# A change to a kernel

A Trainium2 kernel in Tile. Each change is traced through the code before it is run; then its result is given, and at the end why.

## The inputs

The reference program's inputs, by name, type and shape:

~~~text
x: float32 [4, 1024, 256]
ctx_1024: float32 [4, 77, 256]
_lenS2: int32 [4]
L0_attn_ln_w: float32 [256]
L0_attn_ln_b: float32 [256]
L0_attn_Wq: float32 [256, 256]
L0_attn_Wk: float32 [256, 256]
L0_attn_Wv: float32 [256, 512]
L0_attn_conv_q: float32 [256, 4]
L0_attn_conv_k: float32 [256, 4]
L0_attn_conv_v: float32 [512, 4]
L0_attn_Wb: float32 [256, 4]
L0_attn_Wa: float32 [256, 4]
L0_attn_A_log: float32 [4]
L0_attn_dt_bias: float32 [4]
L0_attn_Wg: float32 [256, 512]
L0_attn_norm_w: float32 [128]
L0_attn_Wo: float32 [512, 256]
L0_xattn_Wq: float32 [256, 1024]
L0_xattn_Wk: float32 [256, 1024]
L0_xattn_Wv: float32 [256, 1024]
L0_xattn_Wo: float32 [1024, 256]
L0_xattn_q_norm_w: float32 [64]
L0_xattn_k_norm_w: float32 [64]
L0_ffn_router_w: float32 [8, 256]
L0_ffn_gate_w: float32 [8, 256, 512]
L0_ffn_gate_b: float32 [8, 512]
L0_ffn_up_w: float32 [8, 256, 512]
L0_ffn_up_b: float32 [8, 512]
L0_ffn_down_w: float32 [8, 512, 256]
L0_ffn_down_b: float32 [8, 256]
~~~

## The kernel

This version passes the check below. Parts that the changes do not touch are left out, as marked.

~~~python
from contextlib import ExitStack
from itertools import chain
import numpy as np
import concourse.bass as bass
import concourse.tile as tile
from concourse import mybir
from concourse._compat import with_exitstack
F32 = mybir.dt.float32
I32 = mybir.dt.int32
AF = mybir.ActivationFunctionType
ALU = mybir.AluOpType
AX = mybir.AxisListType
PSUM = bass.MemoryType.PSUM
P = 128
B, T, D = 4, 1024, 256
NS = T // P
KC = D // P
H, HK, HV = 4, 64, 128
DV = H * HV
NCH = (2 * D + DV) // P
NQK = 2 * D // P
KCONV = 4
HALO = KCONV - 1
XH, XD, SC = 16, 64, 77
XC = XH * XD // P
NE, FF = 8, 512
FC = FF // P
EPS = 1e-5
Q = 32
NQ = P // Q
NT = (2 * B * T + NE * (P - 1)) // P
STRIDE = B * T + P
NROW = NE * STRIDE + NE * P
EW = 2 * KC * FF + FC * D
B_G, B_U, B_D = 0, NE * FF, 2 * NE * FF
C_LNW, C_LNB = 0, KC
C_CONV = 2 * KC
C_XQ = C_CONV + NCH * KCONV
C_XK = C_XQ + 1
C_GB = C_XK + 1
C_UB = C_GB + NE * FC
NCOLS = C_UB + NE * FC
R_ALOG, R_DT, R_NW = 0, H, 2 * H
NROWS = 2 * H + HV
K_ID, K_LE, K_GT, K_NGE, K_ONE = range(5)
NSQ = 5
N_POS, N_PART, N_HEAD = 0, SC, SC + 1
N_LT = N_HEAD + 2
N_FREE = N_LT + NE * NE
N_STEP = N_FREE + NE
N_UNIT = N_STEP + max(NT, B * T // P)
NNARROW = N_UNIT + Q * Q // 2
# ... lines 53 to 74 left out
def kernel_body(ctx: ExitStack, tc: tile.TileContext, a: dict, out: bass.AP):
    nc = tc.nc
    mm = nc.tensor.matmul
    def bc(ap, shape):
        return ap.to_broadcast(shape)
    const = ctx.enter_context(tc.tile_pool(name="const", bufs=1))
    ps_pool = ctx.enter_context(tc.tile_pool(name="ps", bufs=8, space=PSUM))
    def bank(name):
        return ps_pool.tile([P, 512], F32, tag="bank", name=name)
    sq = const.tile([P, NSQ, P], F32, name="sq")
    nc.sync.dma_start(out=sq, in_=a["consts"])
    nw = const.tile([P, N_UNIT], F32, name="nw")
    nc.sync.dma_start(out=nw, in_=a["narrow"][:, 0:N_UNIT])
    cols = const.tile([P, NCOLS], F32, name="cols")
    nc.sync.dma_start(out=cols, in_=a["cols"])
    rows = const.tile([P, NROWS], F32, name="rows")
    nc.sync.dma_start(out=rows, in_=a["rows"])
    ident, le, gt, nge, ones = (sq[:, n, :] for n in (K_ID, K_LE, K_GT, K_NGE, K_ONE))
    rw = const.tile([P, KC, NE], F32, name="rw")
    nc.scalar.dma_start(out=rw, in_=a["rwT"].rearrange("(c p) e -> p c e", p=P))
    nhalf = const.tile([P, XH], F32, name="nhalf")
    nc.gpsimd.memset(nhalf, -0.5)
    phalf = const.tile([P, B], F32, name="phalf")
# ... lines 98 to 100 left out
    bd = tc.dram_tile([2 * NE * FC, P], F32, name="bd")
    pbr = bank("pbr")
    nc.tensor.transpose(pbr[0 : 2 * NE * FC, 0:P], cols[:, C_GB:NCOLS], ident)
    br = const.tile([2 * NE * FC, P], F32, name="br")
    nc.vector.tensor_copy(br, pbr[0 : 2 * NE * FC, 0:P])
    nc.sync.dma_start(out=bd, in_=br)
    zero = const.tile([P, 1, D], F32, name="zero")
# ... lines 108 to 113 left out
    xd = tc.dram_tile([NS * B * P, D], F32, name="xd")
    def tokens(i, src=None):
        if src is None:
            return xd[i * B * P : (i + 1) * B * P, :].rearrange("(b p) d -> p b d", b=B)
        return src[:, i * P : (i + 1) * P, :].rearrange("b p d -> p b d")
    def rsqrt(pool, src, n, eps, scale, name):
        r = pool.tile([P, n], F32, tag=name, name=name, bufs=4)
        nc.vector.tensor_scalar(r, src, scale, eps, ALU.mult, ALU.add)
        nc.gpsimd.tensor_tensor(r, r, nhalf[:, :n], ALU.pow)
        return r
    def layernorm(pool, dst, src, name):
        st = pool.tile([P, 6], F32, tag=f"st{name}", name=f"st{name}", bufs=4)
        mv = pool.tile([P, 2], F32, tag=f"mv{name}", name=f"mv{name}", bufs=4)
        nc.vector.bn_stats(st, src)
        nc.vector.bn_aggr(mv, st)
        r = rsqrt(pool, mv[:, 1:2], 1, EPS, 1.0, f"rs{name}")
        nc.vector.tensor_scalar(dst, src, mv[:, 0:1], r, ALU.subtract, ALU.mult)
    def interleave(*gens):
        gens = list(gens)
        while gens:
            for g in list(gens):
                if next(g, gens) is gens:
                    gens.remove(g)
    scan_scope, proj_scope = ExitStack(), ExitStack()
    wp = scan_scope.enter_context(tc.tile_pool(name="dw", bufs=1))
    wk = scan_scope.enter_context(tc.tile_pool(name="dwk", bufs=2))
    slab = scan_scope.enter_context(tc.tile_pool(name="dslab", bufs=3))
    pj = proj_scope.enter_context(tc.tile_pool(name="pj", bufs=1, side="right"))
    wqkv = pj.tile([P, KC, NCH * P], F32, name="wqkv")
    wba = pj.tile([P, KC, 2 * H], F32, name="wba")
    off = 0
# ... lines 145 to 150 left out
    wg = wp.tile([P, KC, DV], F32, name="wg")
    nc.scalar.dma_start(out=wg, in_=a["L0_attn_Wg"].rearrange("(c p) n -> p c n", p=P))
    wo = wp.tile([P, H, D], F32, name="wo")
# ... lines 154 to 156 left out
    nwc = wp.tile([P, 1], F32, name="nwc")
# ... lines 158 to 161 left out
    nega = pj.tile([P, H], F32, name="nega")
# ... lines 163 to 165 left out
    for b in range(B):
        s = wp.tile([P, 2, 2 * HV], F32, tag=f"state{b}", name=f"state{b}")
        nc.gpsimd.memset(s, 0.0)
        state.append(s)
    before = []
# ... lines 171 to 191 left out
    def project(i, made):
        made["x"] = xi = slab.tile([P, B, D], F32, tag="xi", name="xi", bufs=3)
        nc.sync.dma_start(out=xi, in_=tokens(i, a["x"]))
        nT = slab.tile([P, KC, B, HALO + P], F32, tag="nT", name="nT")
# ... lines 196 to 201 left out
        for b in range(B):
            n = pj.tile([P, D], F32, tag="nrm", name="nrm", bufs=4)
# ... lines 204 to 232 left out
        def small(name):
            return slab.tile([P, B, H], F32, tag=name, name=name)
# ... lines 235 to 245 left out
        nc.scalar.activation(u, u, AF.Exp, scale=-1.0)
# ... lines 247 to 268 left out
        ex = slab.tile([P, 3, B, H], F32, tag="ex", name="ex")
        nc.scalar.activation(ex.rearrange("p n b h -> p (n b h)"), pd[:, 0 : 3 * B * H], AF.Exp)
        el = slab.tile([P, B, 2], F32, tag="el", name="el")
# ... lines 272 to 275 left out
        qw = slab.tile([P, B, 2, H], F32, tag="qw", name="qw")
        nc.vector.tensor_copy(qw[:, :, 0, :], ex[:, 0])
        nc.vector.tensor_scalar_mul(qw[:, :, 1, :], ex[:, 0], -1.0)
        kq = [slab.tile([P, 2, B, P], F32, tag=f"kq{r}", name="kq", bufs=3) for r in range(2)]
        pss = bank("pss")
        for r in range(2):
            for n in range(2):
                yield from convolve(kq[r][:, n], (1 - n) * 2 + r, nT)
                sqr = wk.tile([P, B, P], F32, tag="sqr", name="sqr", bufs=3)
# ... lines 285 to 305 left out
    def values(made):
        made["v"] = v = [slab.tile([P, B, P], F32, tag=f"v{c}", name="v", bufs=2) for c in range(H)]
        for c in range(H):
            yield from convolve(v[c], NQK + c, made["nT"])
    def work(name, shape, **kw):
        return wk.tile(shape, F32, tag=name, name=name, **kw)
# ... lines 312 to 319 left out
        mm(pe, lhsT=gt, rhs=ee[:, :, 1, :], start=True, stop=True)
# ... lines 321 to 348 left out
    def blocks(i, made):
        n = NQ * B * H
        mine = slice((i % 2) * n, (i % 2 + 1) * n)
        def diagonal(x, j):
            return x[j * Q : (j + 1) * Q, :, j * Q : (j + 1) * Q]
        def kept(x, j):
            r0 = (i % 2) * n + j * B * H
            return x[r0 : r0 + B * H, :].rearrange("h (s t) -> s h t", s=Q)
        for j in range(NQ):
            nc.sync.dma_start(out=kept(ab, j), in_=diagonal(made["bp"][:, 0], j))
        am = slab.tile([P, Q, Q], F32, tag="am", name="am", bufs=1)
        for half in range(2):
# ... lines 361 to 363 left out
        ut = slab.tile([P, Q // 2, Q], F32, tag="ut", name="ut", bufs=1)
        pr = slab.tile([P, Q // 2, Q], F32, tag="pr", name="pr", bufs=1)
# ... lines 366 to 377 left out
        for half in range(2):
# ... lines 379 to 437 left out
    def scan(i, b, made):
        tt, bp = made["tt"][:, b * H : (b + 1) * H], made["bp"][:, 1, b * H : (b + 1) * H]
        nT, kq = made["nT"], made["kq"]
        pt = bank("ptok")
# ... lines 442 to 488 left out
        py = bank("py")
# ... lines 490 to 546 left out
        so = slab.tile([P, H], F32, tag="so", name="so", bufs=4)
# ... lines 548 to 552 left out
        for kc in range(KC):
# ... lines 554 to 572 left out
        px = bank("px")
# ... lines 574 to 582 left out
    for j in range(2):
        tt = wp.tile([P, B * H, P], F32, tag=f"tt{j}", name=f"tt{j}")
        nc.gpsimd.memset(tt, 0.0)
        tts.append(tt)
    def prepared(i):
        made[i]["bp"] = slab.tile([P, 2, B * H, P], F32, tag="bp", name="bp", bufs=2)
        made[i]["tt"] = tts[i % 2]
        gens = [prepare(i, b, made[i]) for b in range(B)]
        interleave(*(chain(*gens[n::2]) for n in range(2)))
        blocks(i, made[i])
    def inverted(i):
        gens = [invert(b, made[i]) for b in range(B)]
        interleave(*(chain(*gens[n::2]) for n in range(2)))
    def scans(i):
        return [
            chain(scan(i, b, made[i]), scan(i, b + 1, made[i])) for b in range(0, B, 2)
        ]
    interleave(project(0, made[0]))
    prepared(0)
    interleave(values(made[0]), project(1, made[1]))
    inverted(0)
    for i in range(NS - 1):
        prepared(i + 1)
        ahead = [project(i + 2, made[i + 2])] if i + 2 < NS else []
        interleave(*scans(i), chain(values(made[i + 1]), *ahead))
        inverted(i + 1)
    proj_scope.close()
    xw_scope, xkv_scope = ExitStack(), ExitStack()
    xkv = xkv_scope.enter_context(tc.tile_pool(name="xkv", bufs=1, side="right"))
    xwk = xkv.tile([P, KC, XH * XD], F32, name="xwk")
    xwv = xkv.tile([P, KC, XH * XD], F32, name="xwv")
    def xload(w, n):
        nc.sync.dma_start(out=w, in_=a[f"L0_xattn_{n}"].rearrange("(c p) n -> p c n", p=P))
    xload(xwk, "Wk")
    xload(xwv, "Wv")
    interleave(*scans(NS - 1))
    scan_scope.close()
    keep = ctx.enter_context(tc.tile_pool(name="keep", bufs=1))
    xw = xw_scope.enter_context(tc.tile_pool(name="xw", bufs=1))
    xwq = xw.tile([P, KC, XH * XD], F32, name="xwq")
    xwo = xw.tile([P, XC, D], F32, name="xwo")
    xload(xwq, "Wq")
    xload(xwo, "Wo")
    xs = []
    for i in range(NS):
        xt = keep.tile([P, B, D], F32, tag=f"xs{i}", name=f"xs{i}")
        nc.sync.dma_start(out=xt, in_=tokens(i))
        xs.append(xt)
    x_scope = ExitStack()
    xk = x_scope.enter_context(tc.tile_pool(name="xk", bufs=1))
    xp = x_scope.enter_context(tc.tile_pool(name="xp", bufs=2))
    kbd = xk.tile([P, XC, B, 2 * SC], F32, name="kbd")
    nc.gpsimd.memset(kbd, 0.0)
    vs = xk.tile([SC, B, XH * XD], F32, name="vs")
    ctx_scope = ExitStack()
    cp = ctx_scope.enter_context(tc.tile_pool(name="cp", bufs=2))
    cx = cp.tile([SC, B, D], F32, name="cx", bufs=1)
    nc.sync.dma_start(out=cx, in_=a["ctx_1024"].rearrange("b s d -> s b d"))
    leni = cp.tile([P, B], I32, name="leni", bufs=1)
    nc.sync.dma_start(out=leni, in_=a["lens"])
    lens = xk.tile([P, B], F32, name="lens")
    nc.vector.tensor_copy(lens, leni)
    alive = xk.tile([SC, B], F32, name="alive")
    nc.vector.tensor_scalar(alive, lens[:SC], nw[:SC, N_PART : N_PART + 1], None, ALU.is_gt)
    bias = xk.tile([P, B, SC], F32, name="bias")
    for b in range(B):
        nc.vector.tensor_scalar(
            bias[:, b, :], nw[:, N_POS : N_POS + SC], lens[:, b : b + 1], -1e9, ALU.is_ge, ALU.mult
        )
    wqk = xk.tile([P, 1], F32, name="wqk")
    nc.vector.tensor_tensor(wqk, cols[:, C_XQ : C_XQ + 1], cols[:, C_XK : C_XK + 1], ALU.mult)
    cT = cp.tile([P, KC, B * SC], F32, name="cT", bufs=1)
    for c in range(KC):
        pt = bank("pc")
        for b in range(B):
            nc.tensor.transpose(
# ... lines 659 to 661 left out
    def context(b):
        def projected(w, j):
            ps = bank("pkv")
            for kc in range(KC):
                mm(
                    ps[:SC, :],
                    lhsT=cT[:, kc, b * SC : (b + 1) * SC],
                    rhs=w[:, kc, j * 512 : (j + 1) * 512],
                    start=kc == 0,
                    stop=kc == KC - 1,
                )
            return ps[:SC, :]
        for j in range(2):
            pv = projected(xwv, j)
            yield
            nc.scalar.copy(vs[:, b, j * 512 : (j + 1) * 512], pv)
        for j in range(2):
            pk = projected(xwk, j)
            yield
            pk3 = pk.rearrange("p (h d) -> p h d", d=XD)
            ksq = cp.tile([SC, XH // 2, XD], F32, tag="ksq", name="ksq")
            nc.scalar.activation(ksq, pk3, AF.Square)
            ks = cp.tile([SC, XH // 2], F32, tag="ks", name="ks")
            nc.vector.tensor_reduce(ks, ksq, AX.X, ALU.add)
            kr = cp.tile([SC, XH // 2], F32, tag="kr", name="kr")
            nc.vector.tensor_scalar(kr, ks, 1.0 / XD, EPS, ALU.mult, ALU.add)
            nc.gpsimd.tensor_tensor(kr, kr, nhalf[:SC, : XH // 2], ALU.pow)
            nc.gpsimd.tensor_scalar_mul(kr, kr, alive[:, b : b + 1])
            kn = cp.tile([SC, XH // 2, XD], F32, tag="kn", name="kn", bufs=4)
            nc.vector.tensor_tensor(kn, pk3, bc(kr.unsqueeze(2), [SC, XH // 2, XD]), ALU.mult)
            yield
            pt = bank("pkt")
            for c in range(4):
                nc.tensor.transpose(
                    pt[:, c * SC : (c + 1) * SC],
                    kn[:, 2 * c : 2 * c + 2, :].rearrange("p h d -> p (h d)"),
                    ident[:SC, :SC],
                )
            yield
            for q in range(2):
                r = slice(q * XD, (q + 1) * XD)
                nc.vector.tensor_scalar_mul(
                    kbd[r, 4 * j : 4 * j + 4, b, q * SC : (q + 1) * SC],
                    pt[r, 0 : 4 * SC].rearrange("p (c s) -> p c s", s=SC),
                    wqk[r],
                )
    interleave(*(context(b) for b in range(B)))
    ctx_scope.close()
    xkv_scope.close()
    xq = x_scope.enter_context(tc.tile_pool(name="xq", bufs=2))
    def queries(i, t):
        xT = xp.tile([P, KC, B * P], F32, tag="xT", name="xT", bufs=1)
        for c in range(KC):
            pt = bank("pxt")
            for b in range(B):
                nc.tensor.transpose(
                    pt[:, b * P : (b + 1) * P], xs[i][:, b, c * P : (c + 1) * P], ident
                )
            yield
            nc.scalar.copy(xT[:, c, :], pt)
        t["qT"] = qT = xq.tile([P, XC, B * P], F32, tag="qT", name="qT")
        pss = bank("pss")
        for c in range(XC):
            pp = bank("pq")
            for kc in range(KC):
                mm(
                    pp,
                    lhsT=xwq[:, kc, c * P : (c + 1) * P],
                    rhs=xT[:, kc, :],
                    start=kc == 0,
                    stop=kc == KC - 1,
                )
            yield
            nc.scalar.copy(qT[:, c, :], pp)
            qsq = xp.tile([P, B * P], F32, tag="qsq", name="qsq")
            nc.scalar.activation(qsq, pp, AF.Square)
            yield
            for b in range(B):
                mm(
                    pss[:, b * XH + 2 * c : b * XH + 2 * c + 2],
                    lhsT=qsq[:, b * P : (b + 1) * P],
                    rhs=nw[:, N_HEAD : N_HEAD + 2],
                    start=True,
                    stop=True,
                )
        ss = xp.tile([P, B, XH], F32, tag="qss", name="qss")
        nc.vector.tensor_copy(ss.rearrange("p b h -> p (b h)"), pss[:, 0 : B * XH])
        t["ss"] = ss
    def attend(i, b, t):
        rq = rsqrt(xp, t["ss"][:, b, :], XH, XD * EPS, 1.0, "rq")
        sc = xq.tile([P, XH, SC], F32, tag="sc", name="sc", bufs=4)
        for c0, n in ((0, 3), (3, 3), (6, 2)):
            ps = bank("psc")
            for c in range(c0, c0 + n):
                mm(
                    ps[:, (c - c0) * 2 * SC : (c - c0 + 1) * 2 * SC],
                    lhsT=t["qT"][:, c, b * P : (b + 1) * P],
                    rhs=kbd[:, c, b, :],
                    start=True,
                    stop=True,
                )
            yield
            nc.vector.tensor_tensor(
                sc[:, 2 * c0 : 2 * (c0 + n), :],
                ps[:, 0 : n * 2 * SC].rearrange("p (h s) -> p h s", s=SC),
                bc(rq[:, 2 * c0 : 2 * (c0 + n)].unsqueeze(2), [P, 2 * n, SC]),
                ALU.mult,
            )
        nc.gpsimd.tensor_tensor(sc, sc, bc(bias[:, b : b + 1, :], [P, XH, SC]), ALU.add)
        yield
        top = xp.tile([P, XH], F32, tag="top", name="top", bufs=4)
        nc.vector.tensor_reduce(top, sc, AX.X, ALU.max)
        nc.vector.tensor_tensor(sc, sc, bc(top.unsqueeze(2), [P, XH, SC]), ALU.subtract)
        nc.scalar.activation(sc, sc, AF.Exp)
        yield
        den = xp.tile([P, XH], F32, tag="den", name="den", bufs=4)
        nc.vector.tensor_reduce(den, sc, AX.X, ALU.add)
        nc.vector.reciprocal(den, den)
        nc.gpsimd.tensor_tensor(sc, sc, bc(den.unsqueeze(2), [P, XH, SC]), ALU.mult)
        yield
        oT = xp.tile([P, XC, P], F32, tag="oT", name="oT", bufs=4)
        for g in range(4):
            pt = bank("pat")
            for h in range(4):
                nc.tensor.transpose(pt[:SC, h * P : (h + 1) * P], sc[:, 4 * g + h, :], ident)
            yield
            aT = xp.tile([SC, 4, P], F32, tag="aT", name="aT", bufs=3)
            if g % 2:
                nc.scalar.copy(aT.rearrange("p h t -> p (h t)"), pt[:SC, :])
            else:
                nc.vector.tensor_copy(aT.rearrange("p h t -> p (h t)"), pt[:SC, :])
            po = bank("pav")
            for h in range(4):
                r = slice((h % 2) * XD, (h % 2 + 1) * XD)
                mm(
                    po[r, (h // 2) * P : (h // 2 + 1) * P],
                    lhsT=vs[:, b, (4 * g + h) * XD : (4 * g + h + 1) * XD],
                    rhs=aT[:, h, :],
                    start=True,
                    stop=True,
                )
            yield
            nc.scalar.copy(oT[:, 2 * g : 2 * g + 2, :].rearrange("p c t -> p (c t)"), po[:, 0 : 2 * P])
        px = bank("pxo")
        for c in range(XC):
            mm(px[:, 0:D], lhsT=oT[:, c, :], rhs=xwo[:, c, :], start=c == 0, stop=c == XC - 1)
        yield
        x2 = xp.tile([P, D], F32, tag="x2", name="x2")
        nc.vector.tensor_tensor(x2, xs[i][:, b, :], px[:, 0:D], ALU.add)
        layernorm(xp, xs[i][:, b, :], x2, "c")
    t = [{} for _ in range(NS)]
    interleave(queries(0, t[0]))
    for i in range(NS):
        ahead = [queries(i + 1, t[i + 1])] if i + 1 < NS else []
        interleave(*ahead, *(attend(i, b, t[i]) for b in range(B)))
    x_scope.close()
    xw_scope.close()
    ek = ctx.enter_context(tc.tile_pool(name="ek", bufs=1))
    r_scope = ExitStack()
    rp = r_scope.enter_context(tc.tile_pool(name="rp", bufs=1, side="right"))
    wall = ek.tile([P, NE * EW], F32, name="wall")
    for e in range(NE):
        for off, n, w in ((0, "gate_w", FF), (KC * FF, "up_w", FF), (2 * KC * FF, "down_w", D)):
            k = KC if w == FF else FC
            nc.sync.dma_start(
                out=wall[:, e * EW + off : e * EW + off + k * w].rearrange("p (c n) -> p c n", n=w),
                in_=a[f"L0_ffn_{n}"][e].rearrange("(c p) n -> p c n", p=P),
            )
    ball = ek.tile([P, B_D + NE * D], F32, name="ball")
    nc.scalar.dma_start(out=ball[:, 0:B_D].rearrange("p (n c) -> p n c", c=P), in_=bc(bd.rearrange("(o n) c -> o n c", o=1), [P, 2 * NE * FC, P]))
    nc.scalar.dma_start(out=ball[:, B_D:], in_=bc(a["L0_ffn_down_b"].rearrange("(o e) d -> o (e d)", o=1), [P, NE * D]))
    def tiles():
        def t(name, shape, dt=F32):
            return rp.tile(shape, dt, name=name)
        full = t("full", [P, NE, T * B // P])
        nt, upto = t("nt", [P, NE]), t("upto", [P, NE])
        steps = nw[:, N_STEP : N_STEP + T * B // P].unsqueeze(1)
        count = t("count", [P, NE])
        nc.vector.tensor_tensor(count, free, nw[:, N_FREE : N_FREE + NE], ALU.subtract)
        nc.vector.tensor_tensor(
            full, bc(count.unsqueeze(2), [P, NE, T * B // P]), bc(steps, [P, NE, T * B // P]), ALU.is_gt
        )
        nc.vector.tensor_reduce(nt, full, AX.X, ALU.add)
        sq8 = t("sq8", [P, NE, NE])
        lt = nw[:, N_LT : N_LT + NE * NE].rearrange("p (e j) -> p e j", e=NE)
        nc.vector.tensor_tensor(sq8, bc(nt.unsqueeze(1), [P, NE, NE]), lt, ALU.mult)
        nc.vector.tensor_reduce(upto, sq8, AX.X, ALU.add)
        nc.vector.tensor_tensor(upto, upto, nt, ALU.add)
        past = t("past", [P, NT, NE])
        number = bc(nw[:, N_STEP : N_STEP + NT].unsqueeze(2), [P, NT, NE])
        nc.vector.scalar_tensor_tensor(
            past, number, 1.0 / P, bc(upto.unsqueeze(1), [P, NT, NE]), ALU.mult, ALU.is_ge
        )
        ex_, row = t("tex", [P, NT]), t("trow", [P, NT])
        nc.vector.tensor_reduce(ex_, past, AX.X, ALU.add)
        nc.vector.tensor_tensor(past, past, bc(nt.unsqueeze(1), [P, NT, NE]), ALU.mult)
        nc.vector.tensor_reduce(row, past, AX.X, ALU.add)
        nc.vector.scalar_tensor_tensor(
            row, row, -1.0 * P, nw[:, N_STEP : N_STEP + NT], ALU.mult, ALU.add
        )
        nc.vector.scalar_tensor_tensor(row, ex_, 1.0 * STRIDE, row, ALU.mult, ALU.add)
        nc.vector.tensor_scalar_min(ex_, ex_, NE - 1.0)
        ei, ri = (ek.tile([P, NT], I32, name=n) for n in ("ei", "ri"))
        nc.vector.tensor_copy(ei, ex_)
        nc.vector.tensor_copy(ri, row)
        n = NS * B * 2
        flat = at.rearrange("p i b k -> p (i b k)")
        gap = t("gap", [P, n, NE])
        behind = nw[:, N_FREE : N_FREE + NE]
        nc.vector.tensor_scalar(nt, nt, 1.0 * P, -1.0 * STRIDE, ALU.mult, ALU.add)
        nc.vector.scalar_tensor_tensor(
            gap, bc(flat.unsqueeze(2), [P, n, NE]), -1.0 * STRIDE, bc(behind.unsqueeze(1), [P, n, NE]), ALU.add, ALU.is_gt
        )
        nc.vector.tensor_tensor(gap, gap, bc(nt.unsqueeze(1), [P, n, NE]), ALU.mult)
        moved = t("moved", [P, n])
        nc.vector.tensor_reduce(moved, gap, AX.X, ALU.add)
        nc.vector.tensor_tensor(flat, flat, moved, ALU.add)
        nc.vector.tensor_copy(found, at)
        return ei, ri
    slots, found = (ek.tile([P, NS, B, 2], I32, name=n) for n in ("slots", "found"))
    at = ek.tile([P, NS, B, 2], F32, name="at")
    share = ek.tile([P, NS, B, 2], F32, name="share")
    free = ek.tile([P, NE], F32, name="free")
    nc.vector.tensor_copy(free, nw[:, N_FREE : N_FREE + NE])
    def route(i):
        xT = rp.tile([P, KC, B * P], F32, tag="xT", name="xT3")
        for c in range(KC):
            pt = bank("pet")
            for b in range(B):
                nc.tensor.transpose(
                    pt[:, b * P : (b + 1) * P], xs[i][:, b, c * P : (c + 1) * P], ident
                )
            nc.scalar.copy(xT[:, c, :], pt)
        pr = bank("pr")
        lg = pr[:, 0 : B * NE].rearrange("p (b e) -> p b e", b=B)
        for b in range(B):
            for c in range(KC):
                mm(
                    lg[:, b, :],
                    lhsT=xT[:, c, b * P : (b + 1) * P],
                    rhs=rw[:, c, :],
                    start=c == 0,
                    stop=c == KC - 1,
                )
        pw = rp.tile([P, B, NE], F32, tag="pw", name="pw")
        red = rp.tile([P, B], F32, tag="red", name="red")
        def over(x):
            return bc(x.unsqueeze(2), [P, B, NE])
        nc.vector.tensor_reduce(red, lg, AX.X, ALU.max)
        nc.vector.tensor_tensor(pw, lg, over(red), ALU.subtract)
        nc.scalar.activation(pw, pw, AF.Exp)
        nc.vector.tensor_reduce(red, pw, AX.X, ALU.add)
        nc.vector.reciprocal(red, red)
        nc.vector.tensor_tensor(pw, pw, over(red), ALU.mult)
        big, same = (rp.tile([P, B, NE, NE], F32, tag=n, name=n) for n in ("big", "same"))
        pj_, pe_ = bc(pw.unsqueeze(2), [P, B, NE, NE]), bc(pw.unsqueeze(3), [P, B, NE, NE])
        lt = nw[:, N_LT : N_LT + NE * NE].rearrange("p (o e j) -> p o e j", o=1, e=NE)
# ... lines 919 to 922 left out
        rank = rp.tile([P, B, NE], F32, tag="rank", name="rank")
        nc.vector.tensor_reduce(rank, big, AX.X, ALU.add)
        sel = rp.tile([P, 3, B, NE], F32, tag="sel", name="sel")
# ... lines 926 to 928 left out
        got = rp.tile([P, B, 2, NE], F32, tag="got", name="got")
# ... lines 930 to 952 left out
        place = rp.tile([P, B, NE], F32, tag="place", name="place")
        nc.vector.tensor_tensor(
            place,
            pc[:, 0:n].rearrange("p (b e) -> p b e", b=B),
            bc(free.unsqueeze(1), [P, B, NE]),
            ALU.add,
        )
        nc.vector.tensor_tensor(free, free, pn[:, 0:NE], ALU.add)
        nc.vector.tensor_tensor(got, pair, bc(place.unsqueeze(2), [P, B, 2, NE]), ALU.mult)
        nc.vector.tensor_reduce(at[:, i], got, AX.X, ALU.add)
        nc.vector.tensor_copy(slots[:, i], at[:, i])
        for b in range(B):
            for k in range(2):
                ins = nc.gpsimd.indirect_dma_start(
                    out=xg,
                    out_offset=bass.IndirectOffsetOnAxis(ap=slots[:, i, b, k : k + 1], axis=0),
                    in_=xs[i][:, b, :],
# ... lines 970 to 972 left out
    def apart(ins, group):
        ins = getattr(ins, "ins", ins)
        tc.declare_no_dep(ins, group=group, reason="rows of its own")
        tc.add_to_no_dep_group(group, ins)
    for i in range(NS):
        route(i)
    ei, ri = tiles()
    behind = ek.tile([P, NE], I32, name="behind")
    nc.vector.tensor_scalar_add(free, free, 1.0)
    nc.vector.tensor_copy(behind, free)
    for e in range(NE):
        row = nc.values_load(
            behind[0:1, e : e + 1], engines=(mybir.EngineType.SP,), min_val=0, max_val=NROW - P,
            skip_runtime_bounds_check_because="within the expert's rows and the tile behind them",
        )
        apart(nc.sync.dma_start(out=xg[bass.ds(row, P), :], in_=zero[:, 0, :]), "scatter")
    r_scope.close()
    ep = ctx.enter_context(tc.tile_pool(name="ep", bufs=2))
    SP, PE, DVE = (mybir.EngineType.SP, mybir.EngineType.PE, mybir.EngineType.DVE)
    st = [{} for _ in range(NT)]
    def fetch(j):
        t = st[j]
        t["row"] = nc.values_load(
            ri[0:1, j : j + 1], engines=(SP,), min_val=0, max_val=NROW - P,
            skip_runtime_bounds_check_because="a row of its table",
        )
        t["x"] = ep.tile([P, D], F32, tag="mx", name="mx", bufs=4)
        nc.sync.dma_start(out=t["x"], in_=xg[bass.ds(t["row"], P), :])
    def turned(j):
        t = st[j]
        pt = bank("pmx")
        for c in range(KC):
            nc.tensor.transpose(pt[:, c * P : (c + 1) * P], t["x"][:, c * P : (c + 1) * P], ident)
        t["xT"] = ep.tile([P, KC, P], F32, tag="mxT", name="mxT", bufs=3)
        nc.scalar.copy(t["xT"].rearrange("p c n -> p (c n)"), pt[:, 0 : KC * P])
    def hidden(j):
# ... lines 1009 to 1014 left out
        for ps, off in ((pg, 0), (pu, KC * FF)):
# ... lines 1016 to 1023 left out
        sg = ep.tile([P, FF], F32, tag="sg", name="sge", bufs=2)
# ... lines 1025 to 1027 left out
        t["h"] = ep.tile([P, FF], F32, tag="mh", name="mh", bufs=2)
        nc.vector.tensor_tensor(t["h"], pu, sg, ALU.mult)
    def turn_h(j):
        t = st[j]
        pt = bank("pmh")
        for f in range(FC):
            nc.tensor.transpose(pt[:, f * P : (f + 1) * P], t["h"][:, f * P : (f + 1) * P], ident)
        t["hT"] = ep.tile([P, FC, P], F32, tag="mhT", name="mhT", bufs=2)
        nc.scalar.copy(t["hT"].rearrange("p c n -> p (c n)"), pt)
    def down(j):
        t = st[j]
        e = t["e"]
        px = bank("pdn")
        for f in range(FC):
            mm(
                px[:, 0:D],
                lhsT=t["hT"][:, f, :],
                rhs=wall[:, bass.ds(e * EW + 2 * KC * FF + f * D, D)],
                start=f == 0,
                stop=f == FC - 1,
            )
        y = ep.tile([P, D], F32, tag="my", name="my", bufs=3)
        nc.vector.tensor_tensor(y, px[:, 0:D], ball[:, bass.ds(e * D + B_D, D)], ALU.add)
        nc.sync.dma_start(out=yg[j * P : (j + 1) * P, :], in_=y)
    for j in range(-3, NT + 2):
        for step, ahead in ((fetch, 3), (hidden, 0), (turn_h, -1), (turned, 1), (down, -1)):
            if 0 <= j + ahead < NT:
                step(j + ahead)
    def combine(i):
        for b in range(B):
            x = xs[i][:, b, :]
            for k in range(2):
                g = ep.tile([P, D], F32, tag="part", name="part", bufs=4)
                nc.gpsimd.indirect_dma_start(
                    out=g,
                    out_offset=None,
                    in_=yg,
                    in_offset=bass.IndirectOffsetOnAxis(ap=found[:, i, b, k : k + 1], axis=0),
                )
                nc.vector.scalar_tensor_tensor(
                    x, g, share[:, i, b, k : k + 1], x, ALU.mult, ALU.add
                )
            layernorm(ep, x, x, "d")
        nc.sync.dma_start(out=out[:, i * P : (i + 1) * P, :].rearrange("b p d -> p b d"), in_=xs[i])
    for i in range(NS):
        combine(i)
_WHOLE = [
# ... lines 1075 to 1087 left out
    "L0_ffn_down_w",
    "L0_ffn_down_b",
]
def _laid_out(inputs):
    g = {k: np.asarray(v) for k, v in inputs.items()}
    def columns(v, n):
        return np.asarray(v).reshape(n, P).T
    conv = np.concatenate([g[f"L0_attn_conv_{n}"] for n in "qkv"], axis=0)
    cols = np.concatenate(
        [
# ... lines 1098 to 1100 left out
            np.tile(g["L0_xattn_q_norm_w"], P // XD).reshape(P, 1),
            np.tile(g["L0_xattn_k_norm_w"], P // XD).reshape(P, 1),
# ... lines 1103 to 1107 left out
    row = np.concatenate([g["L0_attn_A_log"], g["L0_attn_dt_bias"], g["L0_attn_norm_w"]])
    arrays = {k: g[k] for k in _WHOLE}
    arrays["cols"] = cols
    arrays["rows"] = np.tile(row[None, :], (P, 1))
    arrays["lens"] = np.tile(g["_lenS2"][None, :], (P, 1))
# ... lines 1113 to 1116 left out
def kernel(**inputs):
# ... lines 1118 to 1121 left out
    args = {
        k[3:]: nc.dram_tensor(k, v.shape, mybir.dt.from_np(v.dtype), kind="ExternalInput").ap()
        for k, v in arrays.items()
    }
    out = nc.dram_tensor("out_0", (B, T, D), F32, kind="ExternalOutput").ap()
# ... lines 1127 to 1131 left out
~~~

## The check

Each version is built for the chip and then run in the instruction-level simulator with its race detector on. The run must end, and the outputs must be finite and agree with the reference within bounds. A version can fail by a data race, a semaphore race, a deadlock, NaN or inf, wrong values, a read of memory that it has not written, or a refusal by the build. The simulator fills memory that was never written with NaN and refuses most reads of bytes that still belong to an earlier tile. Tile gives a tile its slot at its first write; tiles of one tag take their slots in the order in which the code first writes them, while other ready work may be reordered; a deadlock over slots is found when the kernel is built.

## Change 1, to the kernel above

~~~diff
--- before.py
+++ after.py
@@ -617,20 +617,21 @@
     xload(xwv, "Wv")
     interleave(*scans(NS - 1))
     scan_scope.close()
-    keep = ctx.enter_context(tc.tile_pool(name="keep", bufs=1))
+    ek = ctx.enter_context(tc.tile_pool(name="ek", bufs=1))
+    wall = ek.tile([P, NE * EW], F32, name="wall")
     xw = xw_scope.enter_context(tc.tile_pool(name="xw", bufs=1))
     xwq = xw.tile([P, KC, XH * XD], F32, name="xwq")
     xwo = xw.tile([P, XC, D], F32, name="xwo")
     xload(xwq, "Wq")
     xload(xwo, "Wo")
-    xs = []
-    for i in range(NS):
-        xt = keep.tile([P, B, D], F32, tag=f"xs{i}", name=f"xs{i}")
-        nc.sync.dma_start(out=xt, in_=tokens(i))
-        xs.append(xt)
+    def slab_in(pool, i):
+        xs = pool.tile([P, B, D], F32, tag="xs", name="xs", bufs=3)
+        nc.sync.dma_start(out=xs, in_=tokens(i))
+        return xs
     x_scope = ExitStack()
     xk = x_scope.enter_context(tc.tile_pool(name="xk", bufs=1))
-    xp = x_scope.enter_context(tc.tile_pool(name="xp", bufs=2))
+    sp = x_scope.enter_context(tc.tile_pool(name="sp", bufs=1))
+    slabs = [slab_in(sp, i) for i in range(2)]
     kbd = xk.tile([P, XC, B, 2 * SC], F32, name="kbd")
     nc.gpsimd.memset(kbd, 0.0)
     vs = xk.tile([SC, B, XH * XD], F32, name="vs")
@@ -707,85 +708,100 @@
                 )
     interleave(*(context(b) for b in range(B)))
     ctx_scope.close()
+    for e in range(NE):
+        for off, n, w in ((0, "gate_w", FF), (KC * FF, "up_w", FF), (2 * KC * FF, "down_w", D)):
+            k = KC if w == FF else FC
+            nc.sync.dma_start(
+                out=wall[:, e * EW + off : e * EW + off + k * w].rearrange("p (c n) -> p c n", n=w),
+                in_=a[f"L0_ffn_{n}"][e].rearrange("(c p) n -> p c n", p=P),
+            )
     xkv_scope.close()
-    xq = x_scope.enter_context(tc.tile_pool(name="xq", bufs=2))
-    def queries(i, t):
-        xT = xp.tile([P, KC, B * P], F32, tag="xT", name="xT", bufs=1)
+    xp = x_scope.enter_context(tc.tile_pool(name="xp", bufs=2))
+    rp = x_scope.enter_context(tc.tile_pool(name="rp", bufs=1))
+    HH = XH // 2
+    def attend(i, b, xs):
+        x = xs[:, b, :]
+        pt = bank("pxt")
         for c in range(KC):
-            pt = bank("pxt")
-            for b in range(B):
-                nc.tensor.transpose(
-                    pt[:, b * P : (b + 1) * P], xs[i][:, b, c * P : (c + 1) * P], ident
-                )
-            yield
-            nc.scalar.copy(xT[:, c, :], pt)
-        t["qT"] = qT = xq.tile([P, XC, B * P], F32, tag="qT", name="qT")
-        pss = bank("pss")
+            nc.tensor.transpose(pt[:, c * P : (c + 1) * P], x[:, c * P : (c + 1) * P], ident)
+        yield
+        xT = xp.tile([P, KC, P], F32, tag="xT", name="xT")
+        nc.scalar.copy(xT.rearrange("p c t -> p (c t)"), pt[:, 0 : KC * P])
+        oT = xp.tile([P, XC, P], F32, tag="oT", name="oT")
+        for half in range(2):
+            yield from heads(b, half, xT, oT[:, half * XC // 2 : (half + 1) * XC // 2])
+        px = bank("pxo")
         for c in range(XC):
-            pp = bank("pq")
-            for kc in range(KC):
+            mm(px[:, 0:D], lhsT=oT[:, c, :], rhs=xwo[:, c, :], start=c == 0, stop=c == XC - 1)
+        yield
+        nc.vector.tensor_tensor(x, x, px[:, 0:D], ALU.add)
+        layernorm(xp, x, x, "c")
+    def heads(b, half, xT, oT):
+        pq = bank("pq")
+        for kc in range(KC):
+            mm(
+                pq,
+                lhsT=xT[:, kc, :],
+                rhs=xwq[:, kc, half * HH * XD : (half + 1) * HH * XD],
+                start=kc == 0,
+                stop=kc == KC - 1,
+            )
+        yield
+        pq3 = pq.rearrange("p (h d) -> p h d", d=XD)
+        qs = xp.tile([P, HH, XD], F32, tag="qs", name="qs", bufs=3)
+        nc.scalar.activation(qs, pq3, AF.Square)
+        rq = xp.tile([P, HH], F32, tag="rq", name="rq", bufs=4)
+        nc.vector.tensor_reduce(rq, qs, AX.X, ALU.add)
+        nc.vector.tensor_scalar_add(rq, rq, XD * EPS)
+        nc.gpsimd.tensor_tensor(rq, rq, nhalf[:, :HH], ALU.pow)
+        yield
+        qs = xp.tile([P, HH, XD], F32, tag="qs", name="qs", bufs=3)
+        nc.vector.tensor_tensor(qs, pq3, bc(rq.unsqueeze(2), [P, HH, XD]), ALU.mult)
+        pt = bank("pqt")
+        for c in range(HH // 2):
+            nc.tensor.transpose(
+                pt[:, c * P : (c + 1) * P],
+                qs[:, 2 * c : 2 * c + 2, :].rearrange("p h d -> p (h d)"),
+                ident,
+            )
+        yield
+        qT = xp.tile([P, HH // 2, P], F32, tag="qT", name="qT")
+        nc.scalar.copy(qT.rearrange("p c t -> p (c t)"), pt)
+        sc = xp.tile([P, HH, SC], F32, tag="sc", name="sc", bufs=3)
+        ntop = xp.tile([P, HH], F32, tag="ntop", name="ntop", bufs=4)
+        den = xp.tile([P, HH], F32, tag="den", name="den", bufs=4)
+        for g in range(2):
+            ps = bank("psc")
+            for c in range(2):
                 mm(
-                    pp,
-                    lhsT=xwq[:, kc, c * P : (c + 1) * P],
-                    rhs=xT[:, kc, :],
-                    start=kc == 0,
-                    stop=kc == KC - 1,
-                )
-            yield
-            nc.scalar.copy(qT[:, c, :], pp)
-            qsq = xp.tile([P, B * P], F32, tag="qsq", name="qsq")
-            nc.scalar.activation(qsq, pp, AF.Square)
-            yield
-            for b in range(B):
-                mm(
-                    pss[:, b * XH + 2 * c : b * XH + 2 * c + 2],
-                    lhsT=qsq[:, b * P : (b + 1) * P],
-                    rhs=nw[:, N_HEAD : N_HEAD + 2],
+                    ps[:, c * 2 * SC : (c + 1) * 2 * SC],
+                    lhsT=qT[:, 2 * g + c, :],
+                    rhs=kbd[:, half * XC // 2 + 2 * g + c, b, :],
                     start=True,
                     stop=True,
                 )
-        ss = xp.tile([P, B, XH], F32, tag="qss", name="qss")
-        nc.vector.tensor_copy(ss.rearrange("p b h -> p (b h)"), pss[:, 0 : B * XH])
-        t["ss"] = ss
-    def attend(i, b, t):
-        rq = rsqrt(xp, t["ss"][:, b, :], XH, XD * EPS, 1.0, "rq")
-        sc = xq.tile([P, XH, SC], F32, tag="sc", name="sc", bufs=4)
-        for c0, n in ((0, 3), (3, 3), (6, 2)):
-            ps = bank("psc")
-            for c in range(c0, c0 + n):
-                mm(
-                    ps[:, (c - c0) * 2 * SC : (c - c0 + 1) * 2 * SC],
-                    lhsT=t["qT"][:, c, b * P : (b + 1) * P],
-                    rhs=kbd[:, c, b, :],
-                    start=True,
-                    stop=True,
-                )
             yield
             nc.vector.tensor_tensor(
-                sc[:, 2 * c0 : 2 * (c0 + n), :],
-                ps[:, 0 : n * 2 * SC].rearrange("p (h s) -> p h s", s=SC),
-                bc(rq[:, 2 * c0 : 2 * (c0 + n)].unsqueeze(2), [P, 2 * n, SC]),
-                ALU.mult,
-            )
-        nc.gpsimd.tensor_tensor(sc, sc, bc(bias[:, b : b + 1, :], [P, XH, SC]), ALU.add)
-        yield
-        top = xp.tile([P, XH], F32, tag="top", name="top", bufs=4)
-        nc.vector.tensor_reduce(top, sc, AX.X, ALU.max)
-        nc.vector.tensor_tensor(sc, sc, bc(top.unsqueeze(2), [P, XH, SC]), ALU.subtract)
-        nc.scalar.activation(sc, sc, AF.Exp)
-        yield
-        den = xp.tile([P, XH], F32, tag="den", name="den", bufs=4)
-        nc.vector.tensor_reduce(den, sc, AX.X, ALU.add)
+                sc[:, 4 * g : 4 * g + 4, :],
+                ps[:, 0 : 4 * SC].rearrange("p (h s) -> p h s", s=SC),
+                bc(bias[:, b : b + 1, :], [P, 4, SC]),
+                ALU.add,
+            )
+        nc.vector.tensor_reduce(ntop, sc, AX.X, ALU.max, negate=True)
+        for h in range(HH):
+            nc.scalar.activation(
+                sc[:, h], sc[:, h], AF.Exp, bias=ntop[:, h : h + 1], accum_out=den[:, h : h + 1]
+            )
+        yield
         nc.vector.reciprocal(den, den)
-        nc.gpsimd.tensor_tensor(sc, sc, bc(den.unsqueeze(2), [P, XH, SC]), ALU.mult)
-        yield
-        oT = xp.tile([P, XC, P], F32, tag="oT", name="oT", bufs=4)
-        for g in range(4):
+        nc.gpsimd.tensor_tensor(sc, sc, bc(den.unsqueeze(2), [P, HH, SC]), ALU.mult)
+        yield
+        for g in range(2):
             pt = bank("pat")
             for h in range(4):
                 nc.tensor.transpose(pt[:SC, h * P : (h + 1) * P], sc[:, 4 * g + h, :], ident)
             yield
-            aT = xp.tile([SC, 4, P], F32, tag="aT", name="aT", bufs=3)
+            aT = xp.tile([SC, 4, P], F32, tag="aT", name="aT")
             if g % 2:
                 nc.scalar.copy(aT.rearrange("p h t -> p (h t)"), pt[:SC, :])
             else:
@@ -793,103 +809,28 @@
             po = bank("pav")
             for h in range(4):
                 r = slice((h % 2) * XD, (h % 2 + 1) * XD)
+                v0 = (half * HH + 4 * g + h) * XD
                 mm(
                     po[r, (h // 2) * P : (h // 2 + 1) * P],
-                    lhsT=vs[:, b, (4 * g + h) * XD : (4 * g + h + 1) * XD],
+                    lhsT=vs[:, b, v0 : v0 + XD],
                     rhs=aT[:, h, :],
                     start=True,
                     stop=True,
                 )
             yield
             nc.scalar.copy(oT[:, 2 * g : 2 * g + 2, :].rearrange("p c t -> p (c t)"), po[:, 0 : 2 * P])
-        px = bank("pxo")
-        for c in range(XC):
-            mm(px[:, 0:D], lhsT=oT[:, c, :], rhs=xwo[:, c, :], start=c == 0, stop=c == XC - 1)
-        yield
-        x2 = xp.tile([P, D], F32, tag="x2", name="x2")
-        nc.vector.tensor_tensor(x2, xs[i][:, b, :], px[:, 0:D], ALU.add)
-        layernorm(xp, xs[i][:, b, :], x2, "c")
-    t = [{} for _ in range(NS)]
-    interleave(queries(0, t[0]))
-    for i in range(NS):
-        ahead = [queries(i + 1, t[i + 1])] if i + 1 < NS else []
-        interleave(*ahead, *(attend(i, b, t[i]) for b in range(B)))
-    x_scope.close()
-    xw_scope.close()
-    ek = ctx.enter_context(tc.tile_pool(name="ek", bufs=1))
-    r_scope = ExitStack()
-    rp = r_scope.enter_context(tc.tile_pool(name="rp", bufs=1, side="right"))
-    wall = ek.tile([P, NE * EW], F32, name="wall")
-    for e in range(NE):
-        for off, n, w in ((0, "gate_w", FF), (KC * FF, "up_w", FF), (2 * KC * FF, "down_w", D)):
-            k = KC if w == FF else FC
-            nc.sync.dma_start(
-                out=wall[:, e * EW + off : e * EW + off + k * w].rearrange("p (c n) -> p c n", n=w),
-                in_=a[f"L0_ffn_{n}"][e].rearrange("(c p) n -> p c n", p=P),
-            )
-    ball = ek.tile([P, B_D + NE * D], F32, name="ball")
-    nc.scalar.dma_start(out=ball[:, 0:B_D].rearrange("p (n c) -> p n c", c=P), in_=bc(bd.rearrange("(o n) c -> o n c", o=1), [P, 2 * NE * FC, P]))
-    nc.scalar.dma_start(out=ball[:, B_D:], in_=bc(a["L0_ffn_down_b"].rearrange("(o e) d -> o (e d)", o=1), [P, NE * D]))
-    def tiles():
-        def t(name, shape, dt=F32):
-            return rp.tile(shape, dt, name=name)
-        full = t("full", [P, NE, T * B // P])
-        nt, upto = t("nt", [P, NE]), t("upto", [P, NE])
-        steps = nw[:, N_STEP : N_STEP + T * B // P].unsqueeze(1)
-        count = t("count", [P, NE])
-        nc.vector.tensor_tensor(count, free, nw[:, N_FREE : N_FREE + NE], ALU.subtract)
-        nc.vector.tensor_tensor(
-            full, bc(count.unsqueeze(2), [P, NE, T * B // P]), bc(steps, [P, NE, T * B // P]), ALU.is_gt
-        )
-        nc.vector.tensor_reduce(nt, full, AX.X, ALU.add)
-        sq8 = t("sq8", [P, NE, NE])
-        lt = nw[:, N_LT : N_LT + NE * NE].rearrange("p (e j) -> p e j", e=NE)
-        nc.vector.tensor_tensor(sq8, bc(nt.unsqueeze(1), [P, NE, NE]), lt, ALU.mult)
-        nc.vector.tensor_reduce(upto, sq8, AX.X, ALU.add)
-        nc.vector.tensor_tensor(upto, upto, nt, ALU.add)
-        past = t("past", [P, NT, NE])
-        number = bc(nw[:, N_STEP : N_STEP + NT].unsqueeze(2), [P, NT, NE])
-        nc.vector.scalar_tensor_tensor(
-            past, number, 1.0 / P, bc(upto.unsqueeze(1), [P, NT, NE]), ALU.mult, ALU.is_ge
-        )
-        ex_, row = t("tex", [P, NT]), t("trow", [P, NT])
-        nc.vector.tensor_reduce(ex_, past, AX.X, ALU.add)
-        nc.vector.tensor_tensor(past, past, bc(nt.unsqueeze(1), [P, NT, NE]), ALU.mult)
-        nc.vector.tensor_reduce(row, past, AX.X, ALU.add)
-        nc.vector.scalar_tensor_tensor(
-            row, row, -1.0 * P, nw[:, N_STEP : N_STEP + NT], ALU.mult, ALU.add
-        )
-        nc.vector.scalar_tensor_tensor(row, ex_, 1.0 * STRIDE, row, ALU.mult, ALU.add)
-        nc.vector.tensor_scalar_min(ex_, ex_, NE - 1.0)
-        ei, ri = (ek.tile([P, NT], I32, name=n) for n in ("ei", "ri"))
-        nc.vector.tensor_copy(ei, ex_)
-        nc.vector.tensor_copy(ri, row)
-        n = NS * B * 2
-        flat = at.rearrange("p i b k -> p (i b k)")
-        gap = t("gap", [P, n, NE])
-        behind = nw[:, N_FREE : N_FREE + NE]
-        nc.vector.tensor_scalar(nt, nt, 1.0 * P, -1.0 * STRIDE, ALU.mult, ALU.add)
-        nc.vector.scalar_tensor_tensor(
-            gap, bc(flat.unsqueeze(2), [P, n, NE]), -1.0 * STRIDE, bc(behind.unsqueeze(1), [P, n, NE]), ALU.add, ALU.is_gt
-        )
-        nc.vector.tensor_tensor(gap, gap, bc(nt.unsqueeze(1), [P, n, NE]), ALU.mult)
-        moved = t("moved", [P, n])
-        nc.vector.tensor_reduce(moved, gap, AX.X, ALU.add)
-        nc.vector.tensor_tensor(flat, flat, moved, ALU.add)
-        nc.vector.tensor_copy(found, at)
-        return ei, ri
     slots, found = (ek.tile([P, NS, B, 2], I32, name=n) for n in ("slots", "found"))
     at = ek.tile([P, NS, B, 2], F32, name="at")
     share = ek.tile([P, NS, B, 2], F32, name="share")
     free = ek.tile([P, NE], F32, name="free")
     nc.vector.tensor_copy(free, nw[:, N_FREE : N_FREE + NE])
-    def route(i):
+    def route(i, xs):
         xT = rp.tile([P, KC, B * P], F32, tag="xT", name="xT3")
         for c in range(KC):
             pt = bank("pet")
             for b in range(B):
                 nc.tensor.transpose(
-                    pt[:, b * P : (b + 1) * P], xs[i][:, b, c * P : (c + 1) * P], ident
+                    pt[:, b * P : (b + 1) * P], xs[:, b, c * P : (c + 1) * P], ident
                 )
             nc.scalar.copy(xT[:, c, :], pt)
         pr = bank("pr")
@@ -966,7 +907,7 @@
                 ins = nc.gpsimd.indirect_dma_start(
                     out=xg,
                     out_offset=bass.IndirectOffsetOnAxis(ap=slots[:, i, b, k : k + 1], axis=0),
-                    in_=xs[i][:, b, :],
+                    in_=xs[:, b, :],
                     in_offset=None,
                 )
                 apart(ins, "scatter")
@@ -975,7 +916,73 @@
         tc.declare_no_dep(ins, group=group, reason="rows of its own")
         tc.add_to_no_dep_group(group, ins)
     for i in range(NS):
-        route(i)
+        if i + 2 < NS:
+            slabs.append(slab_in(sp, i + 2))
+        interleave(*(attend(i, b, slabs[i]) for b in range(B)))
+        route(i, slabs[i])
+        nc.sync.dma_start(out=tokens(i), in_=slabs[i])
+    x_scope.close()
+    xw_scope.close()
+    r_scope = ExitStack()
+    rp = r_scope.enter_context(tc.tile_pool(name="rt", bufs=1, side="right"))
+    bl = ctx.enter_context(tc.tile_pool(name="bl", bufs=1))
+    ball = bl.tile([P, B_D + NE * D], F32, name="ball")
+    nc.scalar.dma_start(
+        out=ball[:, 0:B_D].rearrange("p (n c) -> p n c", c=P),
+        in_=bc(bd.rearrange("(o n) c -> o n c", o=1), [P, 2 * NE * FC, P]),
+    )
+    nc.scalar.dma_start(
+        out=ball[:, B_D:],
+        in_=bc(a["L0_ffn_down_b"].rearrange("(o e) d -> o (e d)", o=1), [P, NE * D]),
+    )
+    def tiles():
+        def t(name, shape, dt=F32):
+            return rp.tile(shape, dt, name=name)
+        full = t("full", [P, NE, T * B // P])
+        nt, upto = t("nt", [P, NE]), t("upto", [P, NE])
+        steps = nw[:, N_STEP : N_STEP + T * B // P].unsqueeze(1)
+        count = t("count", [P, NE])
+        nc.vector.tensor_tensor(count, free, nw[:, N_FREE : N_FREE + NE], ALU.subtract)
+        nc.vector.tensor_tensor(
+            full, bc(count.unsqueeze(2), [P, NE, T * B // P]), bc(steps, [P, NE, T * B // P]), ALU.is_gt
+        )
+        nc.vector.tensor_reduce(nt, full, AX.X, ALU.add)
+        sq8 = t("sq8", [P, NE, NE])
+        lt = nw[:, N_LT : N_LT + NE * NE].rearrange("p (e j) -> p e j", e=NE)
+        nc.vector.tensor_tensor(sq8, bc(nt.unsqueeze(1), [P, NE, NE]), lt, ALU.mult)
+        nc.vector.tensor_reduce(upto, sq8, AX.X, ALU.add)
+        nc.vector.tensor_tensor(upto, upto, nt, ALU.add)
+        past = t("past", [P, NT, NE])
+        number = bc(nw[:, N_STEP : N_STEP + NT].unsqueeze(2), [P, NT, NE])
+        nc.vector.scalar_tensor_tensor(
+            past, number, 1.0 / P, bc(upto.unsqueeze(1), [P, NT, NE]), ALU.mult, ALU.is_ge
+        )
+        ex_, row = t("tex", [P, NT]), t("trow", [P, NT])
+        nc.vector.tensor_reduce(ex_, past, AX.X, ALU.add)
+        nc.vector.tensor_tensor(past, past, bc(nt.unsqueeze(1), [P, NT, NE]), ALU.mult)
+        nc.vector.tensor_reduce(row, past, AX.X, ALU.add)
+        nc.vector.scalar_tensor_tensor(
+            row, row, -1.0 * P, nw[:, N_STEP : N_STEP + NT], ALU.mult, ALU.add
+        )
+        nc.vector.scalar_tensor_tensor(row, ex_, 1.0 * STRIDE, row, ALU.mult, ALU.add)
+        nc.vector.tensor_scalar_min(ex_, ex_, NE - 1.0)
+        ei, ri = (ek.tile([P, NT], I32, name=n) for n in ("ei", "ri"))
+        nc.vector.tensor_copy(ei, ex_)
+        nc.vector.tensor_copy(ri, row)
+        n = NS * B * 2
+        flat = at.rearrange("p i b k -> p (i b k)")
+        gap = t("gap", [P, n, NE])
+        behind = nw[:, N_FREE : N_FREE + NE]
+        nc.vector.tensor_scalar(nt, nt, 1.0 * P, -1.0 * STRIDE, ALU.mult, ALU.add)
+        nc.vector.scalar_tensor_tensor(
+            gap, bc(flat.unsqueeze(2), [P, n, NE]), -1.0 * STRIDE, bc(behind.unsqueeze(1), [P, n, NE]), ALU.add, ALU.is_gt
+        )
+        nc.vector.tensor_tensor(gap, gap, bc(nt.unsqueeze(1), [P, n, NE]), ALU.mult)
+        moved = t("moved", [P, n])
+        nc.vector.tensor_reduce(moved, gap, AX.X, ALU.add)
+        nc.vector.tensor_tensor(flat, flat, moved, ALU.add)
+        nc.vector.tensor_copy(found, at)
+        return ei, ri
     ei, ri = tiles()
     behind = ek.tile([P, NE], I32, name="behind")
     nc.vector.tensor_scalar_add(free, free, 1.0)
@@ -1054,8 +1061,9 @@
             if 0 <= j + ahead < NT:
                 step(j + ahead)
     def combine(i):
+        xs = slab_in(ep, i)
         for b in range(B):
-            x = xs[i][:, b, :]
+            x = xs[:, b, :]
             for k in range(2):
                 g = ep.tile([P, D], F32, tag="part", name="part", bufs=4)
                 nc.gpsimd.indirect_dma_start(
@@ -1068,7 +1076,7 @@
                     x, g, share[:, i, b, k : k + 1], x, ALU.mult, ALU.add
                 )
             layernorm(ep, x, x, "d")
-        nc.sync.dma_start(out=out[:, i * P : (i + 1) * P, :].rearrange("b p d -> p b d"), in_=xs[i])
+        nc.sync.dma_start(out=out[:, i * P : (i + 1) * P, :].rearrange("b p d -> p b d"), in_=xs)
     for i in range(NS):
         combine(i)
 _WHOLE = [
~~~

### Trace

**Step 1. Hunks in order.**
- Hunk 1: pool `keep` and its eight `xs{i}` tiles go. Pool `ek` and `wall` come in their place. `slab_in` makes `[P, B, D]` tiles under tag `xs`, `bufs=3`, and pool `sp` is loaded with two of them first. `xp` is no longer opened here.
- Hunk 2: the `wall` loads move to just after `ctx_scope.close()`. `xp` (`bufs=2`) and `rp` open after `xkv_scope.close()`. `queries` goes, and `attend` with a new `heads` works per batch and per half of the heads. Tags are `xT`, `oT`, `qs`, `rq`, `qT`, `sc`, `ntop`, `den`, `aT`, those of `layernorm`, and the PSUM tag `bank`.
- Hunk 3: `v0` indexing in `vs`. `ball` and `tiles` move later, and `route(i, xs)` takes a slab.
- Hunk 4: the scatter source becomes `xs[:, b, :]`.
- Hunk 5: one loop loads, attends, routes and stores each slab to `xd`. `tiles` now uses a right-side pool `rt`.
- Hunks 6 and 7: `combine` reloads its slab from `xd` through `ep`.

**Step 2. Slabs and `xd`.** Does `combine` read rows that hold the attended values? The loop ends each trip with `nc.sync.dma_start(out=tokens(i), in_=slabs[i])`, and `combine` reads the same `tokens(i)`. This is a tracked RAW on a DRAM tile, with seven trips writing other rows. Trip 0 loads slab 2 into slot 2. Trip 1 loads slab 3 into slot 0, after slab 0's scatter and store. Trip 5 loads slab 7 into slot 1; trips 6 and 7 load nothing. Each release needs only work of an earlier trip, so this tag makes no cycle. The store also follows `layernorm(xp, x, x, "c")`, which writes the same tile.

**Step 3. Names and operands.** `route` uses the `rp` opened in `x_scope`. The name is rebound to `rt` only after the last `route` call, so every call sees the first pool. `xT` in `rp` and `xT` in `xp` are different pools. `ntop` and `rq` are `[P, 8]`. The score add has one PSUM input and one SBUF input on VectorE. GpSimd's operands (`rq`, `nhalf`, `sc`, `den`) are in SBUF, as the Trainium skill's PSUM page requires of that engine. The bias of each `Exp` is a `[P, 1]` pointer. `pq` holds 512 fp32, one bank. `psc` uses 4·77 = 308 columns. Legal as printed.

**Step 4. Arithmetic.** `rq` is (sum + 64·EPS)^-0.5, equal to 1/8 of the inverse root mean square, as the removed `rsqrt(... XD * EPS, 1.0 ...)` gave. For half 1, `kbd` chunks 4 to 7 go with `xwq` columns 512 to 1023 and with `v0` from 512. `oT[:, half * XC // 2 : ...]` gives 0:4 and 4:8. Max subtraction moved into the activation's bias, and the sum into `accum_out`. The values would agree.

**Step 5. Space while attention runs, in bytes per partition.** Small tiles are rounded to 32.
- const, printed: 2560 + 896 + 416 + 544 + 64 + 64 + 32 + 512 + 1024 = 6112.
- `ek`: `wall` 98304, four tables 1024, `free` 32, `ei` and `ri` 576, `behind` 32 = 99968.
- `xw`: 16384.
- `xk`: 19712 + 16384 + 1248 + 96 = 37440.
- `sp`: 3·4096 = 12288.
- `xp`: 2048 + 8192 + 6144 + 128 + 4096 + 7392 + 256 + 4096 + 384 = 32736.
- `rp`, printed: 4096 + 128 + 32 + 2048 + 128 + 384 + 256 + 128 = 7200.

The sum is 212128. The Trainium skill's SBUF page gives about 208 KiB usable. The printed tiles fit with about 700 to spare. Lines 98 to 100 and 930 to 952 may hold more tiles; they are left out, so a space refusal is not shown.

**Step 6. The first rounds of `interleave` for slab 0.** Four `attend` generators advance one segment each per round.
- Round 1: `pxt` of b0, b1, b2, b3 take four banks.
- Round 2: each b writes `xT` (`nc.scalar.copy(xT.rearrange(...), ...)`), enters `heads` and writes `pq` of half 0.

`xT` is `xp.tile([P, KC, P], F32, tag="xT", name="xT")`, so it takes the pool's two slots. b0 gets slot 0 and b1 slot 1. b2 needs one of them back.

When is b0's `xT` free? `for half in range(2): yield from heads(b, half, xT, ...)` passes the same tile to both halves. Its last reader is b0's `pq` matmul of half 1, `lhsT=xT[:, kc, :]`.

**Step 7. Can that half-1 matmul run before b2's copy?** Its output is a `bank` tile. Tiles of that one tag are first written in code order. The order in round 2 is `pq`(b0, half 0), `pq`(b1), `pq`(b2), `pq`(b3). Then come `pqt`, `psc`, `pat` and `pav` of half 0, and only then `pq`(b0, half 1).

So `pq`(b0, half 1) stands behind the first write of `pq`(b2, half 0). That write reads b2's `xT`. b2's `xT` needs slot 0 or 1. Slot 0 is released by `pq`(b0, half 1), and slot 1 by `pq`(b1, half 1), which stands behind it too. The chain closes:

`xT`(b2) → release of `xT`(b0) → `pq`(b0, half 1) → `pq`(b2, half 0) → `xT`(b2).

Could other ready work break it? Reordering leaves the first-write order within a tag as it is, and eight free banks do not help, because the wait is on order. Nothing in the printed code ends `xT`(b0)'s life earlier.

**Step 8. The same shape elsewhere.** `qT` also has two slots. `qT`(b0) is read by `psc` of g = 1, which comes after `psc` of g = 0 for b2, which needs `qT`(b2): a second cycle of the same kind. `oT` has two slots and lives from half 0's `pav` copy to `pxo`, across both halves. The copy of `oT`(b2) waits on b0's `pxo`, and its `pav` bank stays held.

`sc` has three slots for four generators. `sc`(b3) waits for b0's last `pat` transposes, while b3's `psc` of g = 0 keeps its bank. b3's pending `pat` of g = 0 needs the finished `sc`(b3), and it stands ahead of b0's `pat` of g = 1 in tag order. That closes as well.

`qs` with three slots does not close a cycle. A square's slot is freed by its `tensor_reduce`, and a scaled one's by the `pqt` transposes of its own segment. `aT` is freed by the `pav` matmuls next to it.

**Step 9. Remaining places.** The `wall` loads precede every expert matmul, which Tile tracks. `ball` is in `bl`, opened on the left after `x_scope` and `xw_scope` close and before `ep` opens. The FFN phase sheds 32 KiB of `keep` and gains 12 KiB of `xs`, so it shrinks.

**Step 10. Weighing.** The slot cycle in step 7 holds on every schedule that keeps first-write order within a tag, and it arises in slab 0 with four generators over two `xT` slots. The one rival is the margin of about 700 bytes, which depends on lines left out. The forecast is that the build finds a deadlock over slots, first at `xT`.

Verdict before the run: it deadlocks (chance of passing: 5 in 100).

### Result

The version deadlocked.

~~~text
DeadlockException: Deadlock detected!
Tile xs_8988 (needed by I-8989, InstDMACopy from kernel.py::629) is waiting for a slot of tag 'xs' (without tag= or offset=, a tile's tag is its name) of pool 'sp' (bufs=3); all of that tag's slots are held by xs_8001, xs_8003, xs_8269.
Tile xT_8295 (needed by I-8296, InstTensorCopy from kernel.py::729) is waiting for a slot of tag 'xT' (without tag= or offset=, a tile's tag is its name) of pool 'xp' (bufs=2); all of that tag's slots are held by xT_8283, xT_8289.
If the tiles on a line above must be live at the same time, raise bufs= for their tag or give some of them another tag.
  line 1135, in kernel: with tile.TileContext(nc) as tc:
~~~

## Trying a fix

Step 7 found it: `xT_8295` is the third batch's `xT`, and `xT_8283` and `xT_8289` hold both slots of `xp`. `xs_8988` only waits for slab 0, stuck behind it. Running two generators at once also ends step 8's cycles, without new space.

~~~diff
--- before.py
+++ after.py
@@ -919,5 +919,10 @@
         if i + 2 < NS:
             slabs.append(slab_in(sp, i + 2))
-        interleave(*(attend(i, b, slabs[i]) for b in range(B)))
+        interleave(
+            *(
+                chain(attend(i, b, slabs[i]), attend(i, b + 1, slabs[i]))
+                for b in range(0, B, 2)
+            )
+        )
         route(i, slabs[i])
         nc.sync.dma_start(out=tokens(i), in_=slabs[i])
~~~

With two chains, a batch's `xT`, `oT`, `qT` and `sc` take slots whose last readers stand earlier in the code, so two or three slots suffice and each wait points backwards. At most four `bank` tiles are open, so eight banks suffice. No tile is added. The risk that remains is the margin of about 700 bytes, which rests on left-out lines, or a value fault that the deadlock hid; neither looks likely. Chance of passing: 83 in 100.

The patched version passed the check.

The run confirms the cause, and the patch cures the fault for the check; it was not run on a chip. It gives up part of an overlap: two batches in flight, not four. Four slots each for `xT`, `qT`, `oT` and `sc` would add 16800 bytes, against step 5's margin of about 700. The end of step 8's cycles was not tested apart from step 7's.

## Why change 1 failed

The check's rule decides: tiles of one tag are first written in code order, so free banks of tag `bank` cannot let a half-1 `pq` overtake another batch's half-0 `pq`. The kernel before the change also ran four `attend`s at once, but `queries` made one `xT` and one `qT` for the whole slab, and `sc` and `oT` had four slots each.

On a chip. The build stops while the instructions are being ordered, so no program exists and nothing reaches a chip.

The trace in hindsight. The forecast of a deadlock over slots, first at `xT`, was right, and step 7 decided it.

Step 5's sum recounts to 212128, leaving about 700 bytes. That doubt rested on left-out lines, and the run settles it: the patched version keeps every pool and size and builds. Step 2's view of `xs` holds, since that line of the message is a consequence.

Step 8 left the closure of `oT` half argued: `oT`(b2) and `oT`(b3) would wait while b2 and b3 hold all eight banks, ahead of b0's `pxo`. The cycles on `qT`, `oT` and `sc` were not run separately.

To carry over. When a change gives each interleaved generator its own tile that lives across several segments, count the generators in flight against that tag's `bufs`, and check whether the releasing read must wait, through the first-write order or the slots of any tag, for work that needs the tile still waiting.
